# Edge phase: gathered rows transposed by VectorE through a DRAM staging buffer, and source keys taken from the already transposed edge features

A Trainium2 kernel in raw Bass, reviewed for correctness before it was run.

## The reference

~~~python
import numpy as np
import jax
import jax.numpy as jnp
def _softmax(x, axis=-1):
    return jax.nn.softmax(x, axis=axis)
def _gelu(x):
    return jax.nn.gelu(x, approximate=True)
def _silu(x):
    return jax.nn.silu(x)
def _sigmoid(x):
    return jax.nn.sigmoid(x)
def _layernorm(x, axis=-1, eps=1e-05):
    m = jnp.mean(x, axis=axis, keepdims=True)
    v = jnp.var(x, axis=axis, keepdims=True)
    return (x - m) / jnp.sqrt(v + eps)
def _scatter_add(tgt, idx, src, axis=0):
    return tgt.at[idx].add(src)
def _segment_sum(src, seg, n):
    return jax.ops.segment_sum(src, seg, n)
kernel_name = 'mk_gnn_preln_d1_gnn_r64_c80b62'
def setup_inputs(seed: int=0):
    np.random.seed(seed)
    _w = jnp.asarray
    def _rec_inputs():
        import jax
        import jax.numpy as jnp
        _gk = jax.random.key(seed)
        x = -0.0008691 + 1 * jax.random.normal(jax.random.fold_in(_gk, 1), (50000, 128), jnp.float32)
        src = jax.random.randint(jax.random.fold_in(_gk, 2), (12500,), 0, 50000, jnp.int32)
        dst = jax.random.randint(jax.random.fold_in(_gk, 3), (12500,), 0, 50000, jnp.int32)
        _o = jnp.argsort(dst, stable=True)
        src = src[_o]
        dst = dst[_o]
        edge_attr_3 = 0.000463381 + 0.999898 * jax.random.normal(jax.random.fold_in(_gk, 12), (12500, 3), jnp.float32)
        edge_attr_32 = jax.random.uniform(jax.random.fold_in(_gk, 13), (12500, 32), jnp.float32, 0.0, 1)
        edge_attr_5 = 0.000898722 + 1.00012 * jax.random.normal(jax.random.fold_in(_gk, 14), (12500, 5), jnp.float32)
        return (x, src, dst, edge_attr_3, edge_attr_32, edge_attr_5)
    x, src, dst, edge_attr_3, edge_attr_32, edge_attr_5 = _rec_inputs()
    def _L0_gnn_setup():
        import jax, jax.numpy as jnp
        import numpy as np
        N_ATOMS, N_PAIRS, F_DIM, N_RBF = (10000, 4000, 128, 32)
        N_MLPS = 5
        def _silu(x):
            return x * jax.nn.sigmoid(x)
        def _resmlp(x, w1, b1, w2, b2, wout):
            h = x + jnp.dot(_silu(jnp.dot(_silu(x), w1) + b1), w2) + b2
            return jnp.dot(_silu(h), wout)
        key = jax.random.key(seed)
        ks = jax.random.split(key, 16)
        f_scale = F_DIM ** (-0.5)
        r_scale = N_RBF ** (-0.5)
        return {'x': jax.random.normal(ks[0], (N_ATOMS, F_DIM), dtype=jnp.float32), 'rbf': jax.random.uniform(ks[1], (N_PAIRS, N_RBF), dtype=jnp.float32), 'pij': jax.random.normal(ks[2], (N_PAIRS, 3), dtype=jnp.float32), 'dij': jax.random.normal(ks[3], (N_PAIRS, 5), dtype=jnp.float32), 'w_rs': jax.random.normal(ks[4], (N_RBF, F_DIM), dtype=jnp.float32) * r_scale, 'w_rp': jax.random.normal(ks[5], (N_RBF, F_DIM), dtype=jnp.float32) * r_scale, 'w_rd': jax.random.normal(ks[6], (N_RBF, F_DIM), dtype=jnp.float32) * r_scale, 'w_pp': jax.random.normal(ks[7], (F_DIM, 2 * F_DIM), dtype=jnp.float32) * f_scale, 'w_pd': jax.random.normal(ks[8], (F_DIM, 2 * F_DIM), dtype=jnp.float32) * f_scale, 'res_w1': jax.random.normal(ks[9], (N_MLPS, F_DIM, F_DIM), dtype=jnp.float32) * f_scale, 'res_b1': jnp.zeros((N_MLPS, F_DIM), dtype=jnp.float32), 'res_w2': jax.random.normal(ks[10], (N_MLPS, F_DIM, F_DIM), dtype=jnp.float32) * f_scale, 'res_b2': jnp.zeros((N_MLPS, F_DIM), dtype=jnp.float32), 'res_wout': jax.random.normal(ks[11], (N_MLPS, F_DIM, F_DIM), dtype=jnp.float32) * f_scale, 'idx_i': jnp.sort(jax.random.randint(ks[12], (N_PAIRS,), 0, N_ATOMS, dtype=jnp.int32)), 'idx_j': jax.random.randint(ks[13], (N_PAIRS,), 0, N_ATOMS, dtype=jnp.int32)}
    _L0_gnn_all = _L0_gnn_setup()
    _L0_gnn_in = {k: v for k, v in _L0_gnn_all.items() if k in ('w_rs', 'w_rp', 'w_rd', 'w_pp', 'w_pd', 'res_w1', 'res_b1', 'res_w2', 'res_b2', 'res_wout')}
    del _L0_gnn_all
    return {'x': x, 'src': src, 'dst': dst, 'edge_attr_3': edge_attr_3, 'edge_attr_32': edge_attr_32, 'edge_attr_5': edge_attr_5, 'L0_gnn_w_rs': _L0_gnn_in['w_rs'], 'L0_gnn_w_rp': _L0_gnn_in['w_rp'], 'L0_gnn_w_rd': _L0_gnn_in['w_rd'], 'L0_gnn_w_pp': _L0_gnn_in['w_pp'], 'L0_gnn_w_pd': _L0_gnn_in['w_pd'], 'L0_gnn_res_w1': _L0_gnn_in['res_w1'], 'L0_gnn_res_b1': _L0_gnn_in['res_b1'], 'L0_gnn_res_w2': _L0_gnn_in['res_w2'], 'L0_gnn_res_b2': _L0_gnn_in['res_b2'], 'L0_gnn_res_wout': _L0_gnn_in['res_wout']}
def reference(x, src, dst, edge_attr_3, edge_attr_32, edge_attr_5, L0_gnn_w_rs, L0_gnn_w_rp, L0_gnn_w_rd, L0_gnn_w_pp, L0_gnn_w_pd, L0_gnn_res_w1, L0_gnn_res_b1, L0_gnn_res_w2, L0_gnn_res_b2, L0_gnn_res_wout):
    import jax
    import jax.numpy as jnp
    def _L0_gnn_ref(x, rbf, pij, dij, w_rs, w_rp, w_rd, w_pp, w_pd, res_w1, res_b1, res_w2, res_b2, res_wout, idx_i, idx_j):
        import jax, jax.numpy as jnp
        import numpy as np
        N_ATOMS, N_PAIRS, F_DIM, N_RBF = (10000, 4000, 128, 32)
        N_MLPS = 5
        def _silu(x):
            return x * jax.nn.sigmoid(x)
        def _resmlp(x, w1, b1, w2, b2, wout):
            h = x + jnp.dot(_silu(jnp.dot(_silu(x), w1) + b1), w2) + b2
            return jnp.dot(_silu(h), wout)
        n = x.shape[0]
        gs = jnp.dot(rbf, w_rs)
        gp = jnp.dot(rbf, w_rp)[:, None, :] * pij[:, :, None]
        gd = jnp.dot(rbf, w_rd)[:, None, :] * dij[:, :, None]
        xx = _resmlp(x, res_w1[0], res_b1[0], res_w2[0], res_b2[0], res_wout[0])
        xs = _resmlp(x, res_w1[1], res_b1[1], res_w2[1], res_b2[1], res_wout[1])[idx_j]
        xp = _resmlp(x, res_w1[2], res_b1[2], res_w2[2], res_b2[2], res_wout[2])[idx_j]
        xd = _resmlp(x, res_w1[3], res_b1[3], res_w2[3], res_b2[3], res_wout[3])[idx_j]
        s = xx + jax.ops.segment_sum(gs * xs, idx_i, num_segments=n)
        p = jax.ops.segment_sum(gp * xp[:, None, :], idx_i, num_segments=n)
        d = jax.ops.segment_sum(gd * xd[:, None, :], idx_i, num_segments=n)
        pa, pb = jnp.split(jnp.dot(p, w_pp), 2, axis=-1)
        da, db = jnp.split(jnp.dot(d, w_pd), 2, axis=-1)
        y = s + (pa * pb).sum(-2) + (da * db).sum(-2)
        return _resmlp(y, res_w1[4], res_b1[4], res_w2[4], res_b2[4], res_wout[4])
    h = jnp.maximum(_layernorm(x, axis=-1), 0.0)
    x = x + _L0_gnn_ref(h, edge_attr_32, edge_attr_3, edge_attr_5, L0_gnn_w_rs, L0_gnn_w_rp, L0_gnn_w_rd, L0_gnn_w_pp, L0_gnn_w_pd, L0_gnn_res_w1, L0_gnn_res_b1, L0_gnn_res_w2, L0_gnn_res_b2, L0_gnn_res_wout, src, dst)
    return x
_drawn_inputs = setup_inputs
def setup_inputs(seed=0):
    import zlib
    import numpy as np
    out = dict(_drawn_inputs(seed))
    spreads = {'L0_gnn_res_b1': (0.0, 0.1), 'L0_gnn_res_b2': (0.0, 0.1)}
    factors = {}
    for name, (base, spread) in spreads.items():
        noise = np.random.default_rng([zlib.crc32(name.encode()), seed]).standard_normal(out[name].shape)
        drawn = base * np.exp(spread * noise) if base else spread * noise
        out[name] = jnp.asarray(drawn.astype(out[name].dtype))
    for name, factor in factors.items():
        out[name] = (out[name] * factor).astype(out[name].dtype)
    return out
~~~

## The kernel before

This version passed the check below.

Parts that the change does not touch are left out, as marked.

~~~python
import concourse.bass as bass
from concourse import mybir
from contextlib import ExitStack
class Step:
    def __init__(self, i, c, unroll, total):
        if isinstance(i, int):
            i, c = 0, i * unroll + c
        self.i, self.c, self.unroll, self.total = i, c, unroll, total
        self.peeled = isinstance(i, int)
    def live(self, lag=0):
        return not self.peeled or 0 <= self.c - lag < self.total
    def has(self, lag):
        return not self.peeled or self.c - lag >= 0
    def n(self, lag=0):
        return self.i * self.unroll + (self.c - lag)
    def slot(self, lag=0):
        return (self.c - lag) % self.unroll
    def uses(self, lag=0):
        return self.i + (self.c - lag) // self.unroll + 1
def alone(eng, passed):
    eng.sem_inc(passed, 1)
def run_steps(eng, body, unroll, total, first, last_lag, ahead):
# ... lines 23 to 31 left out
def load_group(eng, by_src, er, rq, nxt, s, k, TB, T, done, indices):
    P, C, Q = er.shape[0], er.shape[3], er.shape[0] // TB
    start, n = k * TB * P, min(TB, T - k * TB)
    rows = by_src[start:start + n * P, :].rearrange("(t p) w -> p t w", p=P)
    eng.dma_start(er[:, s, 0:n, :], rows[:, :, 0:C]).then_inc(indices, 16)
    for t in range(n):
        tile = by_src[start + t * P:start + (t + 1) * P, :].rearrange("(q r) w -> r q w", r=Q)
        eng.dma_start(rq[t * Q:(t + 1) * Q, s, :, :], tile).then_inc(done, 16)
    eng.dma_start(nxt[:, s, 0:n], by_src[start + 1:start + n * P + 1, 0:1].rearrange("(t p) w -> p (t w)", p=P),
                  allow_slow_non_contiguous=True).then_inc(done, 16)
def gather_tile(pool, x, xg, er, s, j, done):
    pool.indirect_dma_start(
        out=xg[:, s, j, :], out_offset=None, in_=x,
        in_offset=bass.IndirectOffsetOnAxis(ap=er[:, s, j, 1:2].bitcast(mybir.dt.int32), axis=0)).then_inc(done, 16)
def gnn_kernel(nc, x, src, dst, attr3, attr32, attr5, w_rs, w_rp, w_rd, w_pp, w_pd,
               w1, b1, w2, b2, wout, out):
    fp32, i32, bf16 = mybir.dt.float32, mybir.dt.int32, mybir.dt.bfloat16
    ALU = mybir.AluOpType
    ACT = mybir.ActivationFunctionType
    AX = mybir.AxisListType
    P = 128
    N, F = x.shape
    E = src.shape[0]
    NRBF, NP3, ND5, NMLP = attr32.shape[1], attr3.shape[1], attr5.shape[1], w1.shape[0]
    EPS = 1e-5
    TB = 4
    BLOCK = TB * P
    NB = -(-N // BLOCK)
    ND = 8
    FILL = 4
    NA = NB - ND
    NK = NA + FILL
    NX = 20
    CH = 7
    OH = 14
    PIECES = ((0, 28), (28, 56), (56, 98))
    T = -(-E // P)
    CHUNKS = T // CH
    assert CHUNKS * CH == T
    FULL_P = E // T
    assert T <= 256 and T % OH == 0 and PIECES[-1][1] == T
    REST = E - FULL_P * T
    G = -(-T // TB)
    C_P = 2
    C_D = C_P + NP3
    C_RBF = C_D + ND5
    W = C_RBF + NRBF
    Q = P // TB
    assert NRBF == Q and C_RBF <= Q
    SRC_ROWS = T * P + 1
    SIDES = 2
    SPARE = 1 + TB + SIDES
    PAD = N
    LOW = 256
    HIGH = PAD // LOW + 1
    xb_view = lambda row, dram: dram[row, :].rearrange("(p t) f -> p t f", t=TB)
    ctx = ExitStack()
    with ctx:
        def sb(name, shape, dt=fp32):
            return ctx.enter_context(nc.sbuf_tensor(name, shape, dt))
        def sem(name):
            return ctx.enter_context(nc.semaphore(name))
        by_low = nc.dram_tensor("edges_by_low", [P * T, W], fp32, kind="Internal").ap()
        by_src = nc.dram_tensor("edges_by_src", [SRC_ROWS, W], fp32, kind="Internal").ap()
        htab = nc.dram_tensor("node_h", [N, F], fp32, kind="Internal").ap()
        ysum = nc.dram_tensor("node_sums", [N + SPARE * P, F], fp32, kind="Internal").ap()
# ... lines 98 to 120 left out
        quad = ctx.enter_context(nc.psum_tensor("quad", [P, TB, 512], fp32))
        psum = [quad[:, j, :] for j in range(TB)] + [ctx.enter_context(nc.psum_tensor(f"bank{i}", [P, 512], fp32))[:, :] for i in range(TB, 8)]
# ... lines 123 to 129 left out
        U = 4
# ... lines 131 to 141 left out
        def psb(name, shape, dt=fp32):
            return own.enter_context(nc.sbuf_tensor(name, shape, dt))
# ... lines 144 to 188 left out
        N_SRC = 3
        N_REST = 12
# ... lines 191 to 201 left out
        def first_stage():
            m = 0
            BANK_X = (psum[0], psum[1], psum[2], psum[6])
            BANK_A, BANK_COUNT, BANK_RUN, BANK_O = psum[3], psum[4], psum[5], psum[7]
            passes = (Pass(0, {0: (0, 3), 1: (3, 7)}, ((1, 0), (1, 0), (1, 0), (2, 0), (2, 0), (2, 0), (2, 0)), 2, 4, (0, 2), by_low, LOW),
                      Pass(1, {48: (0, 7)}, ((49, 0), (49, 1), (50, 0), (50, 1), (51, 0), (51, 1), (52, 0)), 52, 53, (48, 53), by_src, HIGH))
            LN_OPS = 20
            LARGE = 32
# ... lines 210 to 251 left out
            def picks_at(k):
# ... lines 253 to 259 left out
                return None
            def h_made(eng):
                for b in range(NB - 4, NB):
                    eng.wait_ge(h_stored[b % 4], 16 * (b // 4 + 1))
# ... lines 264 to 270 left out
            def sync(sp):
                def load_x(b):
                    s = b % NX
                    if b >= NX:
                        if by_vector(b - NX + 1):
                            sp.wait_ge(nrm_v, by_vector(b - NX + 1))
                        sp.wait_ge(nrm_a, b - NX + 1)
                    sp.dma_start(xin[:, s, :, :], xb_view(at(b), x)).then_inc(x_in[s], 16)
                def store(b):
                    s = b % 4
# ... lines 281 to 297 left out
                with nc.allow_non_contiguous_dma(reason="biases to partitions"):
                    sp.dma_start(b1_sb[:, :], b1.rearrange("m k -> k m"), allow_slow_non_contiguous=True).then_inc(s_w, 16)
                    sp.dma_start(b2_sb[:, :], b2.rearrange("m k -> k m"), allow_slow_non_contiguous=True).then_inc(s_w, 16)
                load_x(2)
                load_x(3)
# ... lines 303 to 316 left out
                for k in range(2, NB + 4):
# ... lines 318 to 329 left out
                    if k == 10:
                        for row, parts, each in groups:
                            sp.dma_start(by_src[row:row + parts * each, :].rearrange("(p t) w -> p t w", t=each),
                                         padrow[0:parts, 0:each, :]).then_inc(s_init, 16)
                        for lo in range(0, SPARE, TB):
                            n = min(TB, SPARE - lo)
# ... lines 336 to 346 left out
                for s in s_scat:
                    sp.wait_ge(s, 2 * 16 * CHUNKS)
                sp.wait_ge(s_init, 16 * (-(-SPARE // TB) + len(groups) + ND))
                with nc.allow_non_contiguous_dma(reason="one word of each row"):
                    for g in (0, 1):
                        load_group(sp, by_src, er, rq, nxt, g, g, TB, T, rows_in[g], rows_in[g] if g else first_index_in)
            def gpsimd(pool):
                def keep_pace(ps, t):
                    half = 2 * ps.scatters + 5 * t // 6
                    if half % 2 == 0:
                        pool.wait_ge(xT_done, min(half // 2, NK))
                    else:
                        pool.wait_ge(b_done, min(half // 2 - 2, NK))
                def scatter(ps, c):
                    pool.wait_ge(s_rank, ps.n * CHUNKS + c + 1)
                    for j in range(CH):
                        t = c * CH + j
# ... lines 364 to 378 left out
                nc.gpsimd.memset(earlier[:, :, :], 0.0).then_inc(s_cst, 1)
                pool.wait_ge(s_cst, 2)
                for j in range(1, CH):
                    nc.gpsimd.memset(earlier[:, j, 0:j], 1.0)
                nc.gpsimd.memset(padrow[:, :, :], 0.0)
                nc.gpsimd.memset(base[:, 0:1], 0.0).then_inc(s_cst, 1)
                pool.wait_ge(s_cst, 3)
                nc.gpsimd.memset(padrow[:, :, 0:1], float(PAD)).then_inc(s_cst, 1)
                pool.wait_ge(s_edges, 16 * N_REST)
                nc.gpsimd.tensor_copy(pay[:, :, 0:1], st_src[:, :].unsqueeze(2))
                nc.gpsimd.tensor_copy(pay[:, :, 1:2].bitcast(i32), st_dst[:, :].unsqueeze(2))
                nc.gpsimd.tensor_copy(pay[:, :, C_P:C_D], st3[:, :, :])
                nc.gpsimd.tensor_copy(pay[:, :, C_D:C_RBF], st5[:, :, :])
                nc.gpsimd.tensor_copy(pay[:, :, C_RBF:W], st32[:, :, :]).then_inc(s_pay, 1)
                pool.wait_ge(s_pay, 1)
                for c in range(CHUNKS):
                    scatter(passes[0], c)
                for s in s_scat:
                    pool.wait_ge(s, 16 * CHUNKS)
                for i, (lo, hi) in enumerate(PIECES):
                    nc.gpsimd.dma_start(pay[:, lo:hi, :], by_low.rearrange("(p t) w -> p t w", t=T)[:, lo:hi, :]).then_inc(s_back[i], 16)
                for s in s_back:
                    pool.wait_ge(s, 16)
                pool.wait_ge(s_init, 16 * (-(-SPARE // TB) + len(groups) + ND))
                for c in range(CHUNKS):
                    scatter(passes[1], c)
                for s in s_scat:
                    pool.wait_ge(s, 2 * 16 * CHUNKS)
                for b in range(NB - 4, NB):
                    pool.wait_ge(h_stored[b % 4], 16 * (b // 4 + 1))
                pool.wait_ge(first_index_in, 16)
                for j in range(TB):
                    gather_tile(nc.gpsimd, htab, yin, er, 0, j, gathered[0])
            def vector(dve):
                def stats(b, lo, hi):
                    s = b % NX
                    if lo == 0:
                        dve.wait_ge(x_in[s], 16 * (b // NX + 1))
                    for j in range(lo, hi):
                        last = nc.vector.bn_stats(stat[:, b % 32, j, :], xin[:, s, j, :])
                    if hi == TB:
                        last.then_inc(st_done, 1)
                def norm_step(B, i):
# ... lines 422 to 426 left out
                    V_ = nc.vector
# ... lines 428 to 466 left out
                def centre(b):
                    if b < NB and by_scalar(b) < TB:
                        B = batch_of(b)
                        q, i, s, d = B % 2, (b - batches[B][0]) * TB, b % NX, TB - by_scalar(b)
                        dve.wait_ge(ln_done, (B + 1) * LN_OPS)
                        if b >= 4:
                            dve.wait_ge(xT_done, min(b - 3, NK))
                            dve.wait_ge(h_stored[b % 4], 16 * (b // 4))
                        nc.vector.tensor_tensor(xn[:, b % 4, 0:d, :], xin[:, s, 0:d, :],
                                                means[:, q, i:i + d].unsqueeze(2).to_broadcast([P, d, F]), ALU.subtract).then_inc(xc_done, 1)
                def rectify(b):
                    if b < NB and by_scalar(b) < TB:
                        B = batch_of(b)
# ... lines 480 to 612 left out
            def scalar(act):
                def norm(b, j):
                    if b < NB and TB - by_scalar(b) <= j < TB:
                        B = batch_of(b)
                        q, i, s = B % 2, (b - batches[B][0]) * TB + j, b % NX
                        act.wait_ge(ln_done, (B + 1) * LN_OPS)
                        if b >= 4:
                            act.wait_ge(xT_done, min(b - 3, NK))
                            if j == TB - by_scalar(b):
                                act.wait_ge(h_stored[b % 4], 16 * (b // 4))
# ... lines 623 to 630 left out
                for k in range(NB + 3):
                    if k < NK:
                        act.wait_ge(xT_done, k + 1)
                        if k >= 3:
                            act.wait_ge(a_done, k - 2)
# ... lines 636 to 661 left out
            def tensor(pe):
# ... lines 663 to 681 left out
                for k in range(NK + 2):
                    if k < NK:
# ... lines 684 to 688 left out
                        for j in range(TB):
                            last = nc.tensor.matmul(BANK_X[k % 4][:, j * P:(j + 1) * P], xn[:, k % 4, j, :], ident[:, :],
                                                    start=j == 0, stop=False, is_transpose=True, skip_group_check=True)
                        last.then_inc(xT_done, 1)
                    for ps in passes:
                        if k == ps.chunks:
                            pe.wait_ge(s_base, ps.n + 1)
                            nc.tensor.matmul(BANK_RUN[:, 0:ps.width], ident[:, :], base[:, 0:ps.width], start=False, **start).then_inc(s_run, 1)
                        elif ps.chunk(k):
                            running(ps, ps.chunk(k))
# ... lines 699 to 746 left out
        def final_stage(edges_added, late_done, late_s3_of, ring_x_in, ring_stored):
            m = NMLP - 1
            LAG = 4
            AHEAD = 4 + ND
            BANK_X = (psum[0], psum[1], psum[2], psum[6])
            BANK_A, BANK_O = psum[3], psum[7]
# ... lines 753 to 761 left out
            SQUARE = (1, 3)
            PARTS = P // Q
# ... lines 764 to 784 left out
            def sync(sp):
                def load_x(k, lag):
                    if k.live(lag):
                        s = k.slot(lag)
                        if k.has(lag + 4):
                            sp.wait_ge(row_done, k.n(lag + 3))
                            alone(sp, passed)
                        sp.dma_start(xin[:, s, :, :], xb_view(rows_of(k)(lag), x)).then_inc(x_in[s], 16)
                def load_y(k, lag):
                    if k.live(lag):
# ... lines 795 to 802 left out
                        if in_squares(k, lag):
                            for a in range(PARTS):
                                sp.dma_start(yin[a * Q:(a + 1) * Q, s, :, :].rearrange("r j (c f) -> r j c f", f=Q),
                                             rows[:, a * Q:(a + 1) * Q].rearrange("(c r j) f -> r j c f", r=Q, j=TB)).then_inc(y_in[s], 16)
                        else:
                            sp.dma_start(yin[:, s, :, :], xb_view(rows_of(k)(lag), ysum)).then_inc(y_in[s], 16)
# ... lines 809 to 820 left out
            def vector(dve):
# ... lines 822 to 835 left out
                def body(k):
# ... lines 837 to 839 left out
                    if k.live(3):
                        q = k.slot(3)
                        dve.wait_ge(o_done, k.n(2))
                        dve.wait_ge(x_in[q], k.uses(3) * 16 + x_before[q])
                        if k.has(7):
                            dve.wait_ge(stored[q], k.uses(7) * 16 + stored_before[q])
                        nc.vector.tensor_tensor(rowout[:, q, :, :].rearrange("p t f -> p (t f)"), BANK_O[:, :],
                                                xin[:, q, :, :].rearrange("p t f -> p (t f)"), ALU.add).then_inc(row_done, 1)
                    squares_T(k, -1)
                steps(dve, body)
# ... lines 850 to 937 left out
        with nc.Block() as block:
# ... lines 939 to 942 left out
            @block.gpsimd
            def _(pool):
                for stage in (node, edges):
                    stage[1](pool)
# ... lines 947 to 958 left out
def edge_phase(nc, env):
    fp32, i32 = mybir.dt.float32, mybir.dt.int32
    ALU = mybir.AluOpType
    ACT = mybir.ActivationFunctionType
    AX = mybir.AxisListType
    P, F, TB, G, T, W, Q, NRBF, BLOCK = (env[n] for n in ("P", "F", "TB", "G", "T", "W", "Q", "NRBF", "BLOCK"))
# ... lines 965 to 976 left out
    MLP = (2, 3, 1)
    NC = NP3 + ND5
    SIDES = env["SIDES"]
    def tiles(k):
        return min(TB, T - k * TB)
    hT = sb("hT", [P, 2, BLOCK])
    h2 = sb("h2", [P, 3, BLOCK])
    eA = sb("eA", [P, 2, P])
    eR = sb("eR", [P, 2, P])
    ePD = sb("ePD", [P, 2, 2, P])
    gate = sb("gate", [P, 3, BLOCK])
    mT = sb("mT", [P, 2, 2, BLOCK])
    msg = sb("msg", [P, 2, TB, F])
    AB = sb("AB", [P, TB, 4, F])
    same = sb("same", [P, TB, P])
    srow = sb("src_in_every_row", [P, 2, BLOCK])
    gram = sb("gram", [P, TB, 2, P])
    ends = sb("ends", [P, TB])
    keep = sb("keep", [P, TB])
    edge = sb("edge_segment", [P, TB])
    row_f = sb("row_f", [P, TB])
    row_i = sb("row_i", [P, 2, TB], i32)
    first_last = sb("first_last", [P, TB, SIDES])
    bw = sb("border_weights", [P, TB, NC, SIDES])
    prod = sb("prod", [P, TB, 2, F])
    allsum = sb("allsum", [P, 2, TB, F])
    bsum_sb = sb("border_sums", [P, 2, 4 * F])
    ssum_sb = sb("border_s_sums", [P, 2, F])
    NT = T
# ... lines 1006 to 1016 left out
    bsum = nc.dram_tensor("border_sums_by_tile", [G * TB, Q // SIDES, SIDES, 4 * F], fp32, kind="Internal").ap()
    src_row = nc.dram_tensor("edge_src_row", [1, T * P], fp32, kind="Internal").ap()
    ssum = nc.dram_tensor("border_s_sums_by_tile", [G * TB, Q, F], fp32, kind="Internal").ap()
    BANK_A, BANK_B, BANK_O, BANK_AB = psum[4:8]
    BANK_HT, BANK_T = psum[3], (psum[0], psum[1])
    EARLY = 20
    NE = EARLY * TB
    ITEM_STEPS = 2 + NC.bit_length() - 1
    def sem(nm):
        return env["sem"]("e_" + nm)
    added = [sem(f"added{j}") for j in range(TB)]
    kept = [sem(f"borders_stored{q}") for q in range(2)]
    items_early, items_late, keys_in, item_added = (sem(s) for s in ("items_early", "items_late", "keys_in", "item_added"))
    xT_done, hT_done, s1_done, eT_done = (sem(s) for s in ("xT_done", "hT_done", "s1_done", "eT_done"))
    a_done, s2_done, b_done, h2_done, s3_done, g_ps, gate_done, o_done, msg_done = (
        sem(s) for s in ("a_done", "s2_done", "b_done", "h2_done", "s3_done", "gate_in_psum", "gate_done", "o_done", "msg_done"))
    seg_ps, same_done, gram_done, ab_ps, ab_done, t_done, prod_done = (
        sem(s) for s in ("seg_in_psum", "same_done", "gram_done", "ab_in_psum", "ab_done", "t_done", "prod_done"))
    fl_done, bw_done, bd_ps, bd_done, part_done, sum_done, u_ps, u_done, idx, row_done = (
        sem(s) for s in ("first_last_done", "border_weights_done", "borders_in_psum", "borders_out", "partial_sum_done",
                         "sum_done", "u_in_psum", "u_done", "row_steps", "rows_done"))
    quads_T, src_packed = sem("edge_features_T"), sem("src_packed")
    srow_in = [sem(f"src_row_in{i}") for i in range(2)]
    key_ps, key_done, item_rows, item_ps, item_c, item_steps, item_done = (
        sem(s) for s in ("keys_in_psum", "item_masks_done", "item_rows_done", "item_totals", "item_copies", "item_steps", "item_done"))
    late_xT, late_s1, late_a, late_s2, late_b, late_s3 = (sem(s) for s in (
        "late_xT_done", "late_s1_done", "late_a_done", "late_s2_done", "late_b_done", "late_s3_done"))
    LATE_X, LATE_A = (psum[4], psum[5]), psum[6]
    HALF = FILL + (ND - FILL) // 4 * 2
    assert ND % 4 == 0 and FILL % 2 == 0
    def late_rows(d):
        return xin[:, 4 + d, :, :]
    def late_s3_of(d):
        return xin[:, 4 + d, :, :].rearrange("p t f -> p (t f)")
    def sync(sp):
        def load_late(d):
            done, before = late_x_in[d]
            sp.dma_start(late_rows(d), xb_view(at(NA + d), htab)).then_inc(done, 16)
        def load(k):
            if 2 <= k < G:
                s = k % U
                if k >= U:
                    sp.wait_ge(row_done, k - U + 1)
                    sp.wait_ge(quads_T, k - U + 1)
                    sp.wait_ge(x_in[s], 16 * TB * (k // U))
                with nc.allow_non_contiguous_dma(reason="one word of each row"):
                    load_group(sp, by_src, er, rq, nxt, s, k, TB, T, rows_in[s], rows_in[s])
        def load_src_row(k):
            if k < G:
                s, e = k % 2, tiles(k) * P
                sp.wait_ge(src_packed, 16 * (k + 1))
                if k >= 2:
                    sp.wait_ge(same_done, k - 1)
                sp.dma_start(srow[:, s, 0:e], src_row[0:1, k * BLOCK:k * BLOCK + e].to_broadcast([P, e])).then_inc(srow_in[s], 16)
        def store(t):
            if 0 <= t < G:
                q, n = t % 2, tiles(t)
                sp.wait_ge(bd_done, t + 1)
                sp.dma_start(bsum[t * TB:t * TB + n, :, :, :].rearrange("t c s w -> (t c s) w"), bsum_sb[0:n * Q, q, :]).then_inc(kept[q], 16)
                sp.dma_start(ssum[t * TB:t * TB + n, :, :].rearrange("t r w -> (t r) w"), ssum_sb[0:n * Q, q, :]).then_inc(kept[q], 16)
        def load_items(lo, hi, done):
            for side in range(SIDES):
                out = items[lo:hi, side, :].rearrange("p (c w) -> p c w", c=NC)
                sp.dma_start(out[:, 0:NP3, :], bsum[lo:hi, 0:NP3, side, 0:2 * F]).then_inc(done, 16)
                sp.dma_start(out[:, NP3:NC, :], bsum[lo:hi, 0:ND5, side, 2 * F:4 * F]).then_inc(done, 16)
                sp.dma_start(items_s[lo:hi, side, :], ssum[lo:hi, side, :]).then_inc(done, 16)
        def pack_src_row(k):
            if k < G:
                lo, e = k * BLOCK, tiles(k) * P
                with nc.allow_non_contiguous_dma(reason="one word of each row"):
                    sp.dma_start(src_row[0, lo:lo + e].rearrange("(a b) -> a b", a=16), by_src[lo:lo + e, 0:1].rearrange("(a b) w -> a (b w)", a=16),
                                 allow_slow_non_contiguous=True).then_inc(src_packed, 16)
        pack_src_row(0)
        with nc.allow_non_contiguous_dma(reason="first and last key of each tile"):
            for n, row in enumerate((0, P - 1, P)):
                sp.dma_start(keys[0:NT, n:n + 1], by_src[row:row + (NT - 1) * P + 1:P, 0:1],
                             allow_slow_non_contiguous=True).then_inc(keys_in, 16)
        for k in range(G + 1):
            store(k - 2)
            load(k + 2)
            if k == 0:
                load_src_row(0)
                pack_src_row(1)
            load_src_row(k + 1)
            pack_src_row(k + 2)
            if k == 2:
                h_made(sp)
            if 2 <= k < 2 + ND - FILL:
                load_late(k - 2 + FILL)
            if k == EARLY + 3:
                for t in (EARLY - 2, EARLY - 1):
                    sp.wait_ge(kept[t % 2], 32 * (t // 2 + 1))
                load_items(0, NE, items_early)
        store(G - 1)
        for t in (G - 2, G - 1):
            sp.wait_ge(kept[t % 2], 32 * (t // 2 + 1))
        load_items(NE, NT, items_late)
    def gpsimd(pool):
        def gather(k):
            if 1 <= k < G:
                s = k % U
                pool.wait_ge(rows_in[s], rows_there(k))
                if k >= U:
                    pool.wait_ge(xT_done, k - U + 1)
                for j in range(tiles(k)):
                    gather_tile(nc.gpsimd, htab, xg, er, s, j, x_in[s])
        def add_rows(t):
            if 0 <= t < G:
                pool.wait_ge(u_done, t + 1)
                pool.wait_ge(row_done, t + 1)
                for j in range(tiles(t)):
                    if t >= 1:
                        pool.wait_ge(added[j], 16 * t)
                    nc.gpsimd.indirect_dma_start(
                        out=ysum, out_offset=bass.IndirectOffsetOnAxis(ap=row_i[:, t % 2, j:j + 1], axis=0),
                        in_=urow[:, t % 2, j, :], in_offset=None, compute_op=ALU.add).then_inc(added[j], 16)
        gather(1)
        wait_stored(pool, node_stored)
        for k in range(G + 2):
            add_rows(k - 2)
            gather(k + 2)
        pool.wait_ge(item_rows, 1)
        for n, side in enumerate((1, 0)):
            pool.wait_ge(item_done, n + 1)
            nc.gpsimd.indirect_dma_start(
                out=ysum, out_offset=bass.IndirectOffsetOnAxis(ap=item_row[0:NT, side:side + 1], axis=0),
                in_=item_out[0:NT, side, :], in_offset=None, compute_op=ALU.add).then_inc(item_added, 16)
    def vector(dve):
        def take_h(k):
            if k < G:
                dve.wait_ge(xT_done, k + 1)
                if k >= 2:
                    dve.wait_ge(s1_done, k - 1)
                    dve.wait_ge(h2_done, 3 * (k - 1))
                e = tiles(k) * P
                nc.vector.tensor_copy(hT[:, k % 2, 0:e], BANK_HT[:, 0:e]).then_inc(hT_done, 1)
        def features_T(k):
            if k < G:
                q, s = k % 2, k % U
                if k == 0:
                    dve.wait_ge(first_index_in, 16)
                dve.wait_ge(rows_in[s], rows_there(k))
                if k >= 2:
                    dve.wait_ge(seg_ps, k - 1)
                    dve.wait_ge(g_ps, k - 1)
                nc.vector.transpose(eR[:, q, :].rearrange("p (q r) -> p q r", r=Q), rq[:, s, :, W - Q:W])
                nc.vector.transpose(eA[:, q, :].rearrange("p (q r) -> p q r", r=Q), rq[:, s, :, 0:Q]).then_inc(quads_T, 1)
        def residual(k, m):
            if k < G:
                dve.wait_ge(b_done, 3 * k + m + 1)
                if k >= 1:
                    dve.wait_ge(s3_done, 3 * (k - 1) + m + 1)
                e = tiles(k) * P
                nc.vector.scalar_tensor_tensor(out=h2[:, m, 0:e], in0=BANK_B[:, 0:e], scalar=b2_sb[:, MLP[m]:MLP[m] + 1],
                                               in1=hT[:, k % 2, 0:e], op0=ALU.add, op1=ALU.add).then_inc(h2_done, 1)
        def message(k, m):
            if k < G:
                dve.wait_ge(o_done, 3 * k + m + 1)
                dve.wait_ge(gate_done, k + 1)
                if k >= 2:
                    if m < 2:
# ... lines 1178 to 1184 left out
        def masks(t):
            if 0 <= t < G:
# ... lines 1187 to 1197 left out
                nc.vector.tensor_tensor(gram[:, 0:n, :, :], quad[:, 0:n, 0:2 * P].rearrange("p t (a e) -> p t a e", a=2),
                                        same[:, 0:n, :].unsqueeze(2).to_broadcast([P, n, 2, P]), ALU.mult).then_inc(gram_done, 1)
                nc.vector.tensor_copy(first_last[:, 0:n, 0], same[:, 0:n, 0])
                nc.vector.tensor_tensor(first_last[:, 0:n, 1], same[:, 0:n, P - 1], same[:, 0:n, 0], ALU.is_gt).then_inc(fl_done, 1)
# ... lines 1202 to 1206 left out
                nc.vector.tensor_tensor(edge[:, 0:n], first_last[:, 0:n, 0], first_last[:, 0:n, 1], ALU.add).then_inc(idx, 1)
        def rows(t):
            if 0 <= t < G:
                n = tiles(t)
# ... lines 1211 to 1302 left out
    def scalar(act):
        def silu1(k):
            if k < G:
                act.wait_ge(hT_done, k + 1)
                if k >= 2:
                    act.wait_ge(a_done, 3 * (k - 1))
                e = tiles(k) * P
                nc.scalar.activation(s1[:, k % 2, 0:e], hT[:, k % 2, 0:e], ACT.Silu).then_inc(s1_done, 1)
        def silu2(k, m):
            if k < G:
# ... lines 1313 to 1324 left out
        def edges_T(k):
            if k < G:
                q = k % 2
                act.wait_ge(quads_T, k + 1)
                if k >= 2:
                    act.wait_ge(seg_ps, k - 1)
                nc.scalar.activation(ePD[:, q, 0, :], eA[:, q, :], ACT.Identity, scale=p_rows[:, 0:1])
                nc.scalar.activation(ePD[:, q, 1, :], eA[:, q, :], ACT.Identity, scale=d_rows[:, 0:1]).then_inc(eT_done, 1)
        def gates(k):
            if k < G:
# ... lines 1335 to 1338 left out
                for m in range(3):
                    last = nc.scalar.copy(gate[:, m, 0:n * P].rearrange("p (t e) -> p t e", t=n), quad[:, 0:n, m * P:(m + 1) * P])
                last.then_inc(gate_done, 1)
        def halves(t, j):
            if 0 <= t < G and j < tiles(t):
# ... lines 1344 to 1348 left out
        def borders_out(t):
            if 0 <= t < G:
# ... lines 1351 to 1355 left out
                nc.scalar.copy(bsum_sb[rows, q, :], BANK_AB[rows, :])
                nc.scalar.copy(ssum_sb[rows, q, :], BANK_B[rows, 0:F]).then_inc(bd_done, 1)
        def sums_out(t):
            if 0 <= t < G:
# ... lines 1360 to 1400 left out
            silu2(k, 2)
            silu3(k, 1)
            halves(t, 2)
            silu3(k, 2)
            halves(t, 3)
            silu1(k + 1)
            edges_T(k + 1)
            borders_out(t)
        late_silus(FILL, HALF)
        item_halves()
        late_silus(HALF, ND)
    def tensor(pe):
        def rows_T(k):
            if k < G:
                pe.wait_ge(x_in[k % U], 16 * (TB * (k // U) + tiles(k)))
                if k >= 1:
                    pe.wait_ge(gram_done, k - 1)
                    pe.wait_ge(gate_done, k)
                for j in range(tiles(k)):
                    last = nc.tensor.transpose(BANK_HT[:, j * P:(j + 1) * P], xg[:, k % U, j, :], ident[:, :])
                last.then_inc(xT_done, 1)
        def up(k, m):
            if k < G:
                pe.wait_ge(s1_done, k + 1)
                if k or m:
                    pe.wait_ge(s2_done, 3 * k + m)
                e = tiles(k) * P
                nc.tensor.matmul(BANK_A[:, 0:e], w1_sb[:, MLP[m], :], s1[:, k % 2, 0:e], start=True, stop=True).then_inc(a_done, 1)
        def down(k, m):
            if k < G:
                pe.wait_ge(s2_done, 3 * k + m + 1)
                if m or k >= 1:
                    pe.wait_ge(h2_done, 3 * k + m)
                if m == 0 and k >= 2:
                    pe.wait_ge(bd_done, k - 1)
                e = tiles(k) * P
                nc.tensor.matmul(BANK_B[:, 0:e], w2_sb[:, MLP[m], :], s2[:, m, 0:e], start=True, stop=True).then_inc(b_done, 1)
        def gates(k):
            if k < G:
                q = k % 2
                pe.wait_ge(quads_T, k + 1)
                pe.wait_ge(hT_done, k + 1)
                if k >= 2:
                    pe.wait_ge(prod_done, TB * (k - 1))
                for m in range(3):
                    for j in range(tiles(k)):
                        rows = slice(j * Q, j * Q + NRBF)
                        out = quad[:, j, m * P:(m + 1) * P]
                        if m < 2:
                            last = nc.tensor.matmul(out, wr_sb[rows, m, :], eR[rows, q, :], start=m == 0, stop=True, skip_group_check=True)
                        else:
                            last = nc.tensor.matmul(out, eR[rows, q, :], wr_sb[rows, m, :], start=False, stop=True, skip_group_check=True)
                last.then_inc(g_ps, 1)
        def outp(k, m):
            if k < G:
                pe.wait_ge(s3_done, 3 * k + m + 1)
                if m:
                    pe.wait_ge(msg_done, 3 * k + m)
                elif k >= 2:
                    pe.wait_ge(u_done, k - 1)
                if k == 0 and m == 0:
# ... lines 1462 to 1469 left out
        def seg(t):
            if 0 <= t < G:
                q = t % 2
                pe.wait_ge(eT_done, t + 1)
                if t + 1 < G:
                    pe.wait_ge(gate_done, t + 2)
                else:
                    pe.wait_ge(prod_done, TB * t)
# ... lines 1478 to 1492 left out
        def inner(t, j):
            if 0 <= t < G and j < tiles(t):
                pe.wait_ge(gram_done, t + 1)
                pe.wait_ge(ab_done, TB * t + j + 1)
                if j >= 2:
# ... lines 1498 to 1525 left out
        def key_rows():
            pe.wait_ge(keys_in, 48)
            nc.tensor.transpose(BANK_O[0:NT, 0:NT], keys[0:NT, 0:1].to_broadcast([NT, NT]), ident[0:NT, 0:NT]).then_inc(key_ps, 1)
        def border_totals():
            pe.wait_ge(key_done, 1)
# ... lines 1531 to 1561 left out
                    if e > FILL:
                        pe.wait_ge(late_s2, e - FILL)
                    if e == FILL:
                        pe.wait_ge(msg_done, 3 * G)
                        pe.wait_ge(u_done, G)
                    nc.tensor.matmul(LATE_A[:, :], w1_sb[:, 0, :], s1[:, e % 2, :], start=True, stop=True).then_inc(late_a, 1)
                for e in (d, d + 1):
                    pe.wait_ge(late_s2, e - FILL + 1)
                    nc.tensor.matmul(LATE_X[e % 2][:, :], w2_sb[:, 0, :], s2[:, e % 2, :], start=False, stop=True,
                                     skip_group_check=True).then_inc(late_b, 1)
        node_made(pe)
        node_drained(pe)
        rows_T(0)
        for k in range(G + 2):
            t = k - 1
            if t == G - 1:
                seg(t)
                halves(t, 0)
                sums(t - 1)
                halves(t, 1)
                halves(t, 2)
                halves(t, 3)
                borders(t)
                for j in range(tiles(t)):
                    inner(t, j)
# ... lines 1587 to 1595 left out
            seg(t)
            halves(t, 1)
            up(k, 2)
            down(k, 1)
            outp(k, 0)
            halves(t, 2)
            down(k, 2)
            inner(t, 0)
            outp(k, 1)
            inner(t, 1)
            halves(t, 3)
            inner(t, 2)
            rows_T(k + 1)
            outp(k, 2)
            inner(t, 3)
            borders(t)
        late_blocks(FILL, HALF)
        border_totals()
        late_blocks(HALF, ND)
    def late_done(eng):
        eng.wait_ge(late_s3, ND - FILL)
    def edges_added(eng):
        for j in range(TB):
            eng.wait_ge(added[j], 16 * (G if j < tiles(G - 1) else G - 1))
        eng.wait_ge(item_added, 16 * SIDES)
    return edges_added, late_done, late_s3_of, (sync, gpsimd, vector, scalar, tensor)
_PRE = "L0_gnn_"
_INS = ["x", "src", "dst", "edge_attr_3", "edge_attr_32", "edge_attr_5"] + [
    _PRE + n for n in ("w_rs", "w_rp", "w_rd", "w_pp", "w_pd", "res_w1", "res_b1", "res_w2", "res_b2", "res_wout")]
def kernel(**inputs):
# ... lines 1626 to 1631 left out
    for name in _INS:
        a = _np.ascontiguousarray(inputs[name])
        arrays[f"in_{name}_dram"] = a
        args.append(nc.dram_tensor(f"in_{name}_dram", a.shape, _mybir.dt.from_np(a.dtype), kind="ExternalInput").ap())
    out = nc.dram_tensor("out_0_dram", inputs["x"].shape, _mybir.dt.float32, kind="ExternalOutput").ap()
# ... lines 1637 to 1640 left out
~~~

## The change

The change takes the per-block transposes of gathered node rows off TensorE and off a shared PSUM bank. Blocks 1 to 24 are stored to a DRAM buffer `gx` and read back as 32-row quarters into two idle slots of `xin`. A 32×32-block VectorE transpose then writes `hT` directly, while block 0 keeps the old TensorE path. The row of source keys is now stored from row 0 of each tile in the transposed features `eA` instead of being packed word by word from `by_src`, and gathers are issued ahead of the scatter-adds.

~~~diff
--- before.py
+++ after.py
@@ -989,8 +989,10 @@
     msg = sb("msg", [P, 2, TB, F])
     AB = sb("AB", [P, TB, 4, F])
     same = sb("same", [P, TB, P])
     srow = sb("src_in_every_row", [P, 2, BLOCK])
+    QSLOT = 8 + ND
+    gx = nc.dram_tensor("gathered_rows", [T * P, F], fp32, kind="Internal").ap()
     gram = sb("gram", [P, TB, 2, P])
     ends = sb("ends", [P, TB])
     keep = sb("keep", [P, TB])
     edge = sb("edge_segment", [P, TB])
@@ -1034,8 +1036,9 @@
         sem(s) for s in ("seg_in_psum", "same_done", "gram_done", "ab_in_psum", "ab_done", "t_done", "prod_done"))
     fl_done, bw_done, bd_ps, bd_done, part_done, sum_done, u_ps, u_done, idx, row_done = (
         sem(s) for s in ("first_last_done", "border_weights_done", "borders_in_psum", "borders_out", "partial_sum_done",
                          "sum_done", "u_in_psum", "u_done", "row_steps", "rows_done"))
+    gx_out, xq_in = sem("gathered_rows_out"), [sem(f"gathered_quarters_in{i}") for i in range(2)]
     quads_T, src_packed = sem("edge_features_T"), sem("src_packed")
     srow_in = [sem(f"src_row_in{i}") for i in range(2)]
     key_ps, key_done, item_rows, item_ps, item_c, item_steps, item_done = (
         sem(s) for s in ("keys_in_psum", "item_masks_done", "item_rows_done", "item_totals", "item_copies", "item_steps", "item_done"))
@@ -1047,9 +1050,30 @@
     def late_rows(d):
         return xin[:, 4 + d, :, :]
     def late_s3_of(d):
         return xin[:, 4 + d, :, :].rearrange("p t f -> p (t f)")
+    def quarters(k):
+        return xin[:, QSLOT + k % 2, :, :]
+    def quarters_there(k):
+        return 16 * TB * (k // 2 + k % 2)
     def sync(sp):
+        def rows_out(k):
+            if 1 <= k < G:
+                s, n, lo = k % U, tiles(k), k * BLOCK
+                sp.wait_ge(x_in[s], 16 * (TB * (k // U) + n))
+                sp.dma_start(gx[lo:lo + n * P, :].rearrange("(t p) f -> p t f", p=P), xg[:, s, 0:n, :]).then_inc(gx_out, 16)
+        def rows_back(k):
+            if 1 <= k < G:
+                n, lo = tiles(k), k * BLOCK
+                if k == 1:
+                    h_made(sp)
+                if k >= 3:
+                    sp.wait_ge(hT_done, k - 1)
+                sp.wait_ge(gx_out, 16 * k)
+                rows = gx[lo:lo + n * P, :].rearrange("(b r) f -> r b f", r=Q)
+                for c in range(TB):
+                    into = quarters(k)[c * Q:(c + 1) * Q, :, :].rearrange("r t f -> r (t f)").rearrange("r (b w) -> r b w", w=Q)
+                    sp.dma_start(into[:, 0:n * TB, :], rows[:, :, c * Q:(c + 1) * Q]).then_inc(xq_in[k % 2], 16)
         def load_late(d):
             done, before = late_x_in[d]
             sp.dma_start(late_rows(d), xb_view(at(NA + d), htab)).then_inc(done, 16)
         def load(k):
@@ -1079,27 +1103,26 @@
                 out = items[lo:hi, side, :].rearrange("p (c w) -> p c w", c=NC)
                 sp.dma_start(out[:, 0:NP3, :], bsum[lo:hi, 0:NP3, side, 0:2 * F]).then_inc(done, 16)
                 sp.dma_start(out[:, NP3:NC, :], bsum[lo:hi, 0:ND5, side, 2 * F:4 * F]).then_inc(done, 16)
                 sp.dma_start(items_s[lo:hi, side, :], ssum[lo:hi, side, :]).then_inc(done, 16)
-        def pack_src_row(k):
+        def store_src_row(k):
             if k < G:
-                lo, e = k * BLOCK, tiles(k) * P
-                with nc.allow_non_contiguous_dma(reason="one word of each row"):
-                    sp.dma_start(src_row[0, lo:lo + e].rearrange("(a b) -> a b", a=16), by_src[lo:lo + e, 0:1].rearrange("(a b) w -> a (b w)", a=16),
-                                 allow_slow_non_contiguous=True).then_inc(src_packed, 16)
-        pack_src_row(0)
+                q, n = k % 2, tiles(k)
+                sp.wait_ge(quads_T, k + 1)
+                sp.dma_start(src_row[0, k * BLOCK:k * BLOCK + n * P].rearrange("(t e) -> t e", e=P), eA[0:n * Q:Q, q, :]).then_inc(src_packed, 16)
         with nc.allow_non_contiguous_dma(reason="first and last key of each tile"):
             for n, row in enumerate((0, P - 1, P)):
                 sp.dma_start(keys[0:NT, n:n + 1], by_src[row:row + (NT - 1) * P + 1:P, 0:1],
                              allow_slow_non_contiguous=True).then_inc(keys_in, 16)
         for k in range(G + 1):
             store(k - 2)
             load(k + 2)
             if k == 0:
-                load_src_row(0)
-                pack_src_row(1)
-            load_src_row(k + 1)
-            pack_src_row(k + 2)
+                rows_out(1)
+            rows_back(k + 1)
+            store_src_row(k)
+            load_src_row(k)
+            rows_out(k + 2)
             if k == 2:
                 h_made(sp)
             if 2 <= k < 2 + ND - FILL:
                 load_late(k - 2 + FILL)
@@ -1115,10 +1138,12 @@
         def gather(k):
             if 1 <= k < G:
                 s = k % U
                 pool.wait_ge(rows_in[s], rows_there(k))
-                if k >= U:
-                    pool.wait_ge(xT_done, k - U + 1)
+                if k == U:
+                    pool.wait_ge(xT_done, 1)
+                elif k > U:
+                    pool.wait_ge(gx_out, 16 * (k - U))
                 for j in range(tiles(k)):
                     gather_tile(nc.gpsimd, htab, xg, er, s, j, x_in[s])
         def add_rows(t):
             if 0 <= t < G:
@@ -1132,10 +1157,10 @@
                         in_=urow[:, t % 2, j, :], in_offset=None, compute_op=ALU.add).then_inc(added[j], 16)
         gather(1)
         wait_stored(pool, node_stored)
         for k in range(G + 2):
+            gather(k + 2)
             add_rows(k - 2)
-            gather(k + 2)
         pool.wait_ge(item_rows, 1)
         for n, side in enumerate((1, 0)):
             pool.wait_ge(item_done, n + 1)
             nc.gpsimd.indirect_dma_start(
@@ -1143,21 +1168,26 @@
                 in_=item_out[0:NT, side, :], in_offset=None, compute_op=ALU.add).then_inc(item_added, 16)
     def vector(dve):
         def take_h(k):
             if k < G:
-                dve.wait_ge(xT_done, k + 1)
+                e = tiles(k) * P
+                if k == 0:
+                    dve.wait_ge(xT_done, 1)
+                    nc.vector.tensor_copy(hT[:, 0, 0:e], BANK_HT[:, 0:e]).then_inc(hT_done, 1)
+                    return
+                dve.wait_ge(xq_in[k % 2], quarters_there(k))
                 if k >= 2:
                     dve.wait_ge(s1_done, k - 1)
                     dve.wait_ge(h2_done, 3 * (k - 1))
-                e = tiles(k) * P
-                nc.vector.tensor_copy(hT[:, k % 2, 0:e], BANK_HT[:, 0:e]).then_inc(hT_done, 1)
+                nc.vector.transpose(hT[:, k % 2, 0:e], quarters(k).rearrange("p t f -> p (t f)")[:, 0:e]).then_inc(hT_done, 1)
         def features_T(k):
             if k < G:
                 q, s = k % 2, k % U
                 if k == 0:
                     dve.wait_ge(first_index_in, 16)
                 dve.wait_ge(rows_in[s], rows_there(k))
                 if k >= 2:
+                    dve.wait_ge(src_packed, 16 * (k - 1))
                     dve.wait_ge(seg_ps, k - 1)
                     dve.wait_ge(g_ps, k - 1)
                 nc.vector.transpose(eR[:, q, :].rearrange("p (q r) -> p q r", r=Q), rq[:, s, :, W - Q:W])
                 nc.vector.transpose(eA[:, q, :].rearrange("p (q r) -> p q r", r=Q), rq[:, s, :, 0:Q]).then_inc(quads_T, 1)
@@ -1409,17 +1439,13 @@
         late_silus(FILL, HALF)
         item_halves()
         late_silus(HALF, ND)
     def tensor(pe):
-        def rows_T(k):
-            if k < G:
-                pe.wait_ge(x_in[k % U], 16 * (TB * (k // U) + tiles(k)))
-                if k >= 1:
-                    pe.wait_ge(gram_done, k - 1)
-                    pe.wait_ge(gate_done, k)
-                for j in range(tiles(k)):
-                    last = nc.tensor.transpose(BANK_HT[:, j * P:(j + 1) * P], xg[:, k % U, j, :], ident[:, :])
-                last.then_inc(xT_done, 1)
+        def first_rows_T():
+            pe.wait_ge(x_in[0], 16 * TB)
+            for j in range(TB):
+                last = nc.tensor.transpose(BANK_HT[:, j * P:(j + 1) * P], xg[:, 0, j, :], ident[:, :])
+            last.then_inc(xT_done, 1)
         def up(k, m):
             if k < G:
                 pe.wait_ge(s1_done, k + 1)
                 if k or m:
@@ -1438,10 +1464,14 @@
         def gates(k):
             if k < G:
                 q = k % 2
                 pe.wait_ge(quads_T, k + 1)
-                pe.wait_ge(hT_done, k + 1)
+                if k == 0:
+                    pe.wait_ge(hT_done, 1)
+                else:
+                    pe.wait_ge(gate_done, k)
                 if k >= 2:
+                    pe.wait_ge(gram_done, k - 1)
                     pe.wait_ge(prod_done, TB * (k - 1))
                 for m in range(3):
                     for j in range(tiles(k)):
                         rows = slice(j * Q, j * Q + NRBF)
@@ -1570,9 +1600,9 @@
                     nc.tensor.matmul(LATE_X[e % 2][:, :], w2_sb[:, 0, :], s2[:, e % 2, :], start=False, stop=True,
                                      skip_group_check=True).then_inc(late_b, 1)
         node_made(pe)
         node_drained(pe)
-        rows_T(0)
+        first_rows_T()
         for k in range(G + 2):
             t = k - 1
             if t == G - 1:
                 seg(t)
@@ -1604,9 +1634,8 @@
             outp(k, 1)
             inner(t, 1)
             halves(t, 3)
             inner(t, 2)
-            rows_T(k + 1)
             outp(k, 2)
             inner(t, 3)
             borders(t)
         late_blocks(FILL, HALF)
~~~

## The check

The check is the build for the chip, then a run in the instruction-level simulator with its race detector on. The run must end, and the outputs must be finite and agree with the reference within bounds. The ways it can end:

A. it passes
B. a data race: two accesses to the same memory (SBUF, PSUM or DRAM) that nothing orders, a PSUM bank conflict among them
C. a semaphore race: a wait that different increments can meet, or an increment or clear that is not ordered with a wait and can change what the wait sees
D. deadlock or hang: instructions wait on each other for ever, whether the build finds the cycle, the simulator stops, or the run times out
E. NaN or inf turns up in an output or on the way
F. wrong values: finite, but they differ from the reference by more than the check allows
G. a read of memory that was never written or still holds another tile's data, or an access out of bounds
H. the build refuses the kernel: no space, an operand or instruction that the hardware rules do not allow, or a check of the builder such as low-precision accumulation
I. the chip stops the program with an error

## The review, before the run

Sizes: T=98, TB=4, G=25, U=4, Q=32, NX=20, ND=8. `tiles(24)` is 2.

**Layout.** `rows[r, b, f]` is `gx[lo + 32b + r, f]`, and quarter c puts `f = 32c + w` at partition `32c + r`, column `32b + w`. Transposing each 32×32 block in place gives `hT[32c+w, 32b+r]` = feature 32c+w of edge 32b+r, as needed. `n * TB` equals n·128/32, so the two-tile block matches too. `features_T` already uses fp32 block transposes of this kind.

**Slots 16 and 17 of `xin`.**
- The first stage last fills them with blocks 96 and 97. `rows_back(1)` calls `h_made(sp)`, which waits for the h stores of blocks 94 to 97, so their x has been read.
- Late blocks use slots 4 to 11 and the final ring uses 0 to 3.
- Reuse is held by `sp.wait_ge(hT_done, k - 1)`, which means `take_h(k-2)` has finished.
- No other alias of these slots is visible in the shown code.

**`xq_in`.** Each trip adds 64. `16 * TB * (k // 2 + k % 2)` gives 64, 64, 128, 128 for k=1..4. This is right for both parities, since k=0 does not count.

**`gx_out`.** `rows_back(k)` waits for 16k when exactly k stores have been issued. `rows_out(k+1)` follows that wait, so only one store is in flight and no increment can stand in for another.

**`xg` reuse.** `gather(4)` waits for `xT_done` 1, the only increment left. Later gathers wait for `gx_out` 16(k−4), when the store has finished reading the slot. SP has waited for all 24 stores before the final stage can overwrite `yin`.

**`x_in`.** `rows_out` waits for 16·(4·(k//4)+n). The next gather on that slot cannot start earlier, so the count is exact.

**`eA` and `src_row`.**
- `eA[32t, q, :]` is column 0 of tile t, the source key.
- `store_src_row` waits for `quads_T` k+1.
- `features_T(k)` waits for `src_packed` 16(k−1), so the buffer stored two blocks earlier is free.
- `load_src_row(k)` waits for 16(k+1), and its `same_done` wait is unchanged.
- The source AP steps 32 partitions, but in dim 0. The Trainium skill's DMA page objects to partition steps in later dims.

**PSUM `quad`.**
- `gates(k)` used to inherit its safety from `hT_done`. It now names `gate_done` k and, from k=2, `gram_done` k−1.
- The retained `prod_done` wait covers `BANK_T` in banks 0 and 1. For k=0, `hT_done` covers the copy out of `BANK_HT`.
- `start=m == 0` still clears each bank, so removing the transposes leaves no stale accumulation bits.

**Deadlock.**
- Trip 0: `rows_out(1)` needs `gather(1)`, which precedes the pool's `wait_stored`. `rows_back(1)` comes before any wait on `features_T`.
- SP trip k waits on `bd_done` k−1. ACT runs `borders_out(k-2)` at the end of its trip k−1.
- It also waits on `row_done` k−1, `hT_done` k, `quads_T` k+1, `same_done` k−1 and `gather(k+2)`. That gather sits behind `add_rows(k-3)`, whose sums belong to TensorE trip k−1.
- `take_h(k+1)` needs `rows_back(k+1)` from SP trip k. `masks(k-1)` needs SP trip k−1. No cycle appears.
- At the end, trip 23 issues `rows_back(24)` and trip 24 issues the last key store.

**Numerics and build.** Both transposes move values unchanged. SBUF does not grow, and only three semaphores are added.

**Least trust.** SP's serial order deserves it. `rows_back(k+1)` now stands behind `load(k+2)`, which waits for `row_done`. The VectorE loop is not shown. If it ran `rows(k-2)` after `take_h(k+1)` in one trip, it would hang. The mask-then-row chain suggests `rows(t)` runs one trip earlier. Next come an unshown `xin` alias and an unshown wait on the edge phase's `xT_done`.

Chances: A 0.80, B 0.05, C 0.02, D 0.05, E 0.01, F 0.02, G 0.01, H 0.03, I 0.01.

Forecast: A

## The result

The version passed the check. It also gave the right result on a Trainium2 chip.

## Which parts matter

Each of these was run through the same check:

- the change without its part at lines 1147 to 1152 (from `dve.wait_ge(xT_done, k + 1)`) of the kernel before: deadlocked ("DeadlockException: Deadlock detected! / simulate(): machine quiescent with 11 timeline(s) still parked — deadlock: /   core 0 I-13344: parked on SemWait { wait: SyncWait { sync_type: semaphore, id: 193, ant_name: Some("e_s1_done"), wait_mode: sem_ge_imm, wait_value: Some(2), wait_reg: None }, receive_overhead_ns: 12 }")

## Why

The version passed the check with the race detector on and gave the right result on a Trainium2 chip. One run with a part left out is shown, and it concerns `take_h`.

**`take_h`, decided by a run.** `first_rows_T()` runs once, before TensorE's loop, and adds 1 to the edge phase's `xT_done` (the first stage has a different semaphore under the same variable name). No other printed line of the new version increments it. The old body of `take_h` waits `dve.wait_ge(xT_done, k + 1)`, so block 0 passes and block 1 waits for a 2 that never comes.
- The dependants stand downstream. `silu1` for block 1 waits for `hT_done` 2, and `up` for block 1 waits for `s1_done` 2.
- The printed message names that wait: `e_s1_done` with value 2. Among the printed waits, only `up` at k = 1 fits. `take_h(3)` also waits for 2, but VectorE is stopped earlier at `take_h(1)`.
- This is a missing increment, not a cycle. The new body avoids it with `dve.wait_ge(xq_in[k % 2], quarters_there(k))`.

The rest is read from the code. Each slip named below is not run.

**The staging buffer `gx`.** `rows_back(k)` waits `sp.wait_ge(gx_out, 16 * k)` before reading. In SP's order that wait stands before `rows_out(k + 1)`, so one store is in flight at a time and the count is exact. Without the wait, the read-back could fetch rows not yet landed.

**`xin` slots 16 and 17.** With NB = 98 and NX = 20 they last held blocks 96 and 97. `h_made(sp)`, called for k = 1, covers the stores of blocks 94 to 97. From k = 3, `sp.wait_ge(hT_done, k - 1)` means `take_h(k - 2)` has read the slot. One less in that count would no longer by itself show that VectorE has finished reading those quarters.

**`xg` slots.** Block 0 never enters `gx`, so `gather(4)` waits for `xT_done` 1. Later gathers wait `pool.wait_ge(gx_out, 16 * (k - U))`, which covers the store of block k − 4. Keeping the old `xT_done` wait would stop `gather(5)`, since the count stays at 1.

**`eA` and `src_row`.** `store_src_row(k)` waits for `quads_T` k + 1. `load_src_row(k)` comes next on SP and waits for `src_packed` 16(k + 1), so two key stores are never in flight together. `features_T(k)` can therefore trust 16(k − 1) to mean that block k − 2 was read out of the same half of `eA`.

**PSUM `quad`.** The old wait `hT_done` k + 1 carried the waits of `rows_T` with it. From block 1, `hT` no longer passes through PSUM, so `gates` names them itself: `pe.wait_ge(gate_done, k)` and, from k = 2, `pe.wait_ge(gram_done, k - 1)`. For block 0, `hT_done` 1 still protects `BANK_HT`. On TensorE, `seg(k - 2)` also waits for `gate_done` k and `inner(k - 2, 0)` for `gram_done` k − 1, so from k = 2 the direct waits may repeat what the engine's own order already gives; no run dropped them.

**Layout.** Row 32b + r, feature 32c + w lands at partition 32c + r, column 32b + w. VectorE's 32×32 block transpose moves it to partition 32c + w, column 32b + r.

**Not settled.** Whether each added wait is needed by itself, and whether moving `gather(k + 2)` ahead of `add_rows(k - 2)` matters beyond speed. No timing is shown.

## On a chip

A simulator pass alone leaves open how DMA landings and engine overlaps fall in time on silicon; the chip result shown closes this only for the run made. The Trainium skill's DMA page says two DMAs on one queue are unordered and only the full increment means the data has landed, and the code waits for full counts on `gx_out`, `xq_in` and `src_packed`.

## The review in hindsight

The forecast of A was right. Its useful steps included the count on `gx_out`, where the review saw that "`rows_out(k+1)` follows that wait, so only one store is in flight", and the PSUM paragraph, which noticed that `gates` "used to inherit its safety from `hT_done`" and matched the new direct waits to what was lost.

It also called `xT_done` 1 "the only increment left". That is the fact behind the shown deadlock: a consumer left on the old count stops at block 1. The review applied it to `gather(4)` and checked `take_h` through `xq_in`, which was enough.

One small gap: for `src_packed` it listed the waits without saying why a partial count from the next store cannot satisfy them. The answer is in SP's order, `store_src_row(k)` followed directly by `load_src_row(k)`. Its leftover doubts, the order of VectorE's loop, an unshown `xin` alias and an unseen `xT_done` wait, were closed by the passing run.

## What to carry to other kernels

When a producer that ran on every trip is cut to one trip, list every wait on its semaphore and give a new source to each that relied on a dropped trip; the run with the old `take_h` shows that one left behind stops the kernel, and that the printed wait can sit two engines downstream. When data no longer passes through a buffer, look for waits that relied on that passage and name them directly. For a DRAM round trip that waits for each store in turn on one counter, rather than for the total of all its stores, check that the full count is awaited before the next store is issued, since the DMA page says a shared count can be filled by a later transfer.
